# Two transformer layers with attention, routed top-two experts and gated experts

A Trainium2 kernel in raw Bass, and a series of changes to it. Each change is traced through the code, then its result is given.

The kernel walks 32 groups of 128 × 2 tokens through a software pipeline. `steps` runs steps -4 to 11 unrolled, 12 to 27 in a two-trip loop, and 28 to 35 unrolled, once per layer. In each step TensorE does the attention and router products, ScalarE copies and exponentiates, VectorE does statistics, softmax maxima and routing, gpsimd computes inverse deviations and sends or fetches rows by index, and the sync engine loads data. Between the layers, 72 expert tiles of 256 rows are loaded from `lists`, passed through their expert and stored in `louts`; layer 1 gathers them back and finishes with four gated experts. Each engine runs its own program, and counting semaphores such as `s_done`, `ln_rs`, `scattered` and `rows_out` order work between engines and DMAs.

## The inputs

The reference program's inputs, by name, type and shape:

~~~text
x: float32 [128, 64, 128]
ctx_1024: float32 [128, 64, 128]
mask_Bx1x1xS2_if1: int32 [128, 1, 1, 64]
g_xattn: float32 [2]
g_ffn: float32 [2]
L0_xattn_Wq: float32 [128, 128]
L0_xattn_bq: float32 [128]
L0_xattn_Wk: float32 [128, 128]
L0_xattn_bk: float32 [128]
L0_xattn_Wv: float32 [128, 128]
L0_xattn_bv: float32 [128]
L0_xattn_Wo: float32 [128, 128]
L0_xattn_bo: float32 [128]
L0_ffn_router_w: float32 [8, 128]
L0_ffn_W1: float32 [8, 128, 512]
L0_ffn_b1: float32 [8, 512]
L0_ffn_W2: float32 [8, 512, 128]
L0_ffn_b2: float32 [8, 128]
L1_xattn_Wv: float32 [8, 8]
L1_xattn_Wk: float32 [8, 8]
L1_xattn_Wq: float32 [8, 8]
L1_xattn_Wo: float32 [128, 128]
L1_xattn_bo: float32 [128]
L1_ffn_gate_w: float32 [128, 4]
L1_ffn_gate_b: float32 [4]
L1_ffn_dp_w1: float32 [128, 64]
L1_ffn_dp_b1: float32 [64]
L1_ffn_dp_w2: float32 [64, 1]
L1_ffn_dp_b2: float32 [1]
L1_ffn_ew1: float32 [4, 128, 256]
L1_ffn_eb1: float32 [4, 256]
L1_ffn_ew2: float32 [4, 256, 128]
L1_ffn_eb2: float32 [4, 128]
~~~

## The kernel

This version passes the check below. Parts that the changes do not touch are left out, as marked.

~~~python
import numpy as np
import concourse.bass as bass
from concourse import mybir
from contextlib import ExitStack
F32 = mybir.dt.float32
F32R = mybir.dt.float32r
BF16 = mybir.dt.bfloat16
I32 = mybir.dt.int32
ALU = mybir.AluOpType
ACT = mybir.ActivationFunctionType
AX = mybir.AxisListType.X
P = 128
B, S, DM = 128, 64, 128
H, DK = 16, 8
TOK = B * S
TILES = TOK // P
GROUPS = TILES // 2
GT = 2 * P
VW = 2 * DK + 2
E0, F0 = 8, 512
FB0 = F0 // P
E1, F1 = 4, 256
FB1 = F1 // P
CH = 512
HD1 = DM // 2
ET = 256
NT = 2 * TOK // ET + E0
RE = TOK + ET
EPS = 1e-5
BIG = 3e38
NEG = -1e20
SCALES = (DK ** -0.5, DM ** -0.5)
ROUND = 12582912.0
C_ID, C_TRI, C_IND = 0, 128, 256
C_BLK = 384
C_DESC = C_BLK + 4
C_BASE = C_DESC + E0
C_ROW = C_BASE + E0
C_THR = C_ROW + NT
C_TIE = C_THR + TOK // ET
C_ALL = C_TIE + E1 * E1
# ... lines 42 to 52 left out
    c[:, C_THR:C_THR + TOK // ET] = ET * np.arange(TOK // ET)
    c[:, C_TIE:C_ALL] = np.tril(np.ones((E1, E1)), -1).reshape(-1)
    return c
def at(u, k, mult=1, add=0, per=2):
    if isinstance(u, int):
        return mult * (per * u + k) + add
    return u * (per * mult) + (mult * k + add)
SETUP, LATE = 16 * 8, 16 * 15
STEPS = 8
LOOP0, LOOP1 = 12, 28
MAIN = GROUPS - STEPS
RB = 4
TAIL = {25: 28, 27: 30, 29: 32, 31: 34}
LAST_ROWS = {28: ((20, 0, 1), (21, 0)), 29: ((21, 1), (22, 0, 1)), 30: ((23, 0, 1), (24, 0)), 31: ((24, 1), (25, 0, 1)),
             32: ((26, 0, 1), (27, 0)), 33: ((27, 1), (28, 0, 1), (29, 0, 1)), 34: (), 35: ((30, 0, 1), (31, 0, 1))}
BLOCKS = MAIN // RB + len(TAIL)
ORDER = (2, 3, 0, 1)
def carry(touch, value):
    if not isinstance(value, int):
        touch()
class Group:
    def __init__(self, u, k, layer):
        self.u, self.k, self.layer, self.par = u, k, layer, k % 2
    def plus(self, d):
        return Group(self.u, self.k + d, self.layer)
    def real(self):
        return not isinstance(self.u, int) or 0 <= self.k < GROUPS
    def at(self, mult=1, add=0):
        return at(self.u, self.k, mult, add, STEPS)
    def count(self, mult=1, add=0):
        return at(self.u, self.k, mult, add + mult * GROUPS * self.layer, STEPS)
    def half_count(self):
        return self.u * (8 * STEPS) + 16 * (self.k // 2 + 1 + GROUPS // 2 * self.layer)
    def in_main(self):
        return not isinstance(self.u, int) or self.k < MAIN
    def ends_block(self):
        return self.k % RB == RB - 1 if self.in_main() else self.k % 2 == 1
    def slot_count(self, back=0):
        return self.u * 64 + 64 * (self.k // STEPS + 1 - back)
    def block(self, add=0):
        if self.in_main():
            return self.u * (STEPS // RB) + (self.k // RB + add)
        return MAIN // RB + (self.k - MAIN) // 2 + add
    def block_tiles(self):
        if self.in_main():
            return 2 * RB, self.u * (2 * STEPS) + 2 * RB * (self.k // RB)
        return 4, 2 * (self.k - 1)
def ln_step(g):
    return at(g.u, g.k, 1, 3 + g.layer * (GROUPS + 4), STEPS)
def wait(eng, sem, value):
    if not isinstance(value, int) or value > 0:
        eng.wait_ge(sem, value)
def build(nc, A, out):
    with ExitStack() as ctx:
        def sb(name, shape, dt=F32):
            return ctx.enter_context(nc.sbuf_tensor(name, shape, dt))
        def sem(name):
            return ctx.enter_context(nc.semaphore(name))
        ps_s = ctx.enter_context(nc.psum_tensor("ps_s", [P, 4, 512], F32))
        ps_p = ctx.enter_context(nc.psum_tensor("ps_p", [P, 2, 512], F32))
        ps_m = ctx.enter_context(nc.psum_tensor("ps_m", [P, 2, 512], F32))
# ... lines 114 to 154 left out
        PT = [sb(f"PT{i}", [P, 512]) for i in range(4)]
        rden = sb("rden", [P, 2, 8, 2])
        On = [sb(f"On{i}", [P, 2, DM]) for i in range(2)]
        OT = [sb(f"OT{i}", [P, GT]) for i in range(2)]
# ... lines 159 to 202 left out
        def part(col, n):
            return rounded[:, col:col + n]
# ... lines 205 to 208 left out
        def late(col, n):
            return xn3T[:, col:col + n]
        w2s = [late(F0 * i, F0) for i in range(2)]
        hT = [late(2 * F0 + FB0 * ET * i, FB0 * ET).rearrange("p (f t) -> p f t", f=FB0) for i in range(2)]
        EX = 2 * F0 + 2 * FB0 * ET
# ... lines 214 to 236 left out
        lists = nc.dram_tensor("lists", [E0 * RE, DM], F32, kind="Internal").ap()
        louts = nc.dram_tensor("louts", [NT * ET, DM], F32, kind="Internal").ap()
# ... lines 239 to 312 left out
        def steps(eng, layer, step):
            for s in range(-4, LOOP0):
                step(Group(0, s, layer))
            with eng.Fori(0, (LOOP1 - LOOP0) // STEPS) as u:
                for k in range(STEPS):
                    step(Group(u, LOOP0 + k, layer))
            for s in range(LOOP1, GROUPS + 4):
                step(Group(0, s, layer))
        def router_due(g, off, tail_off):
            b = g.plus(off)
            if b.real() and b.in_main() and b.ends_block():
                return b
            if isinstance(g.u, int):
                for end, at_step in TAIL.items():
                    if tail_off is not None and g.k == at_step + tail_off:
                        return Group(0, end, g.layer)
            return None
        def sl(t, n=1):
            return slice(t, t + n) if isinstance(t, int) else bass.ds(t, n)
        block = ctx.enter_context(nc.Block())
        @block.sync
        def _(sp):
            def load_ctx(g):
# ... lines 336 to 339 left out
                if g.layer == 1:
                    sp.wait_ge(s_done, g.count(4, -4))
                    sp.dma_start(mrow[g.par][:, :, :], negm[:, sl(g.at(2), 2), :]).then_inc(kbd_in[g.par], 16)
                    for h in range(H):
                        rows = slice(DK * h, DK * h + DK)
# ... lines 345 to 370 left out
            def step(g):
                if g.plus(2).real() and (g.layer or not isinstance(g.u, int) or g.k >= 0):
                    load_ctx(g.plus(2))
                if g.layer == 0 and isinstance(g.u, int) and g.k == 0:
                    for dst, src in ((w1a[:, :].rearrange("p (e f) -> p e f", e=E0), A["L0_ffn_W1"].rearrange("e d f -> d e f")),
                                     (w2a[:, :].rearrange("p (e f d) -> p (e f) d", e=E0, f=FB0),
                                      A["L0_ffn_W2"].rearrange("e (f p) d -> p (e f) d", p=P)),
                                     (b1a[:, :], A["b1a"]),
                                     (b2a, A["b2a"].partition_broadcast(P)),
                                     (c1[:, :], A["c1"]),
                                     (c2[:, :, :].rearrange("p e d -> p (e d)"), A["c2"].partition_broadcast(P))):
                        sp.dma_start(dst, src).then_inc(experts_in, 16)
# ... lines 383 to 385 left out
                n = sp.value_load(cnti[0:1, e:e + 1], min_val=0, max_val=TOK)
                sp.dma_start(lists[bass.ds(n + e * RE, ET), :].rearrange("(p b) d -> p (b d)", p=P),
                             zero[:, :]).then_inc(zeros_in, 16)
            sp.wait_ge(zeros_in, 16 * E0)
            sp.wait_ge(plan_ready, 1)
            for slot in scattered:
                sp.wait_ge(slot, 64 * GROUPS // STEPS)
            def load_rows(u, k):
                wait(sp, et_done, at(u, k, 1, -3, 4))
                r = sp.value_load(tri_row[0:1, sl(at(u, k, per=4))], min_val=0, max_val=E0 * RE - ET)
                sp.dma_start(xin[k % 4], lists[bass.ds(r, ET), :].rearrange("(t p) d -> p t d", p=P)).then_inc(
                    rows_in[k % 4], 16)
            def store_rows(u, k):
                sp.wait_ge(yo_ready, at(u, k, 1, 1, 4))
                sp.dma_start(louts[sl(at(u, k, ET, 0, 4), ET), :].rearrange("(t p) d -> p t d", p=P),
                             yo[k % 2]).then_inc(rows_out[k % 2], 16)
            for k in range(8):
                load_rows(0, k)
                if k >= 6:
                    store_rows(0, k - 6)
            with sp.Fori(2, NT // 4) as u:
                for k in range(4):
                    load_rows(u, k)
                    store_rows(u, k - 6)
            for k in range(NT - 6, NT):
                store_rows(0, k)
            sp.wait_ge(yo_ready, NT)
            for dst, src in ((v1.rearrange("p (e f) -> p e f", e=E1), A["L1_ffn_ew1"].rearrange("e d f -> d e f")),
                             (v2.rearrange("p (e f d) -> p (e f) d", e=E1, f=FB1),
                              A["L1_ffn_ew2"].rearrange("e (f p) d -> p (e f) d", p=P))):
                sp.dma_start(dst, src).then_inc(v_in, 16)
            sp.wait_ge(wo_scaled, 2)
            steps(sp, 1, step)
            ov = out.rearrange("(t p) d -> p t d", p=P)
            def store_out(c):
                sp.wait_ge(acc_y, c * (4 * E1) + 4 * E1)
                sp.dma_start(ov[:, sl(c * 4, 4), :], x[:, sl(c * 4, 4), :]).then_inc(out_st, 16)
            with sp.Fori(0, TILES // 4) as c:
                store_out(c)
            sp.wait_ge(out_st, 16 * (TILES // 4))
        @block.gpsimd
        def _(pool):
            def touch(i):
                nc.gpsimd.tensor_tensor(spare[:, i:i + 1], spare[:, 4:5], spare[:, 4:5], ALU.add)
            def inverse_deviations(g):
                if g.plus(-2).real():
                    pool.wait_ge(lnf_mv, g.plus(-2).count(2, 2))
                if g.plus(2).real():
                    pool.wait_ge(lnq_mv, g.plus(2).count(2, 2))
                nc.gpsimd.tensor_tensor(ve[:, :], mv[:, :, 1], eps4[:, :], ALU.add).then_inc(ln_ve, 1)
                pool.wait_ge(ln_ve, ln_step(g))
                nc.gpsimd.tensor_tensor(rs[:, :], ve[:, :], mhalf[:, :], ALU.pow).then_inc(ln_rs, 1)
            def rows_plus_constant(g):
                if g.layer == 0:
                    if isinstance(g.u, int) and g.k == 4:
                        pool.wait_ge(x_in1, 16)
                else:
                    pool.wait_ge(comb_done, g.at(2, 2))
                wait(pool, x1_ready, g.count(1, -1))
                nc.gpsimd.tensor_tensor(xc[g.par][:, :, :], x[:, sl(g.at(2), 2), :],
                                        orow[g.layer][:, :].unsqueeze(1).to_broadcast([P, 2, DM]),
                                        ALU.add).then_inc(xc_ready, 1)
            def scatter(g, slots):
                pool.wait_ge(pos_ready, g.block(1))
                pool.wait_ge(xn2_ready, g.count(2, 2))
                carry(lambda: touch(g.par), g.at())
                for slot in slots:
                    for t in range(2):
                        if g.in_main():
                            i = 2 * (g.k % RB) + t
                            where = pos[:, slot, i:i + 1]
                        else:
                            i = 2 * g.par + t
                            where = pos_end[:, (g.k - MAIN) // 2, slot, i:i + 1]
                        nc.gpsimd.indirect_dma_start(lists, bass.IndirectOffsetOnAxis(ap=where, axis=0),
                                                     xn2r[:, g.k % STEPS, t, :], None).then_inc(scattered[g.k % STEPS], 16)
            def gather(g):
                i = g.par
                wait(pool, comb_done, g.at(2, -2))
                carry(lambda: touch(2), g.at())
                nc.gpsimd.tensor_copy(gi[i][:, :].rearrange("p (s t) -> p s t", s=2),
                                      place[:, :, sl(g.at(2), 2)]).then_inc(gi_ready, 1)
                pool.wait_ge(gi_ready, g.at(1, 1))
                carry(lambda: touch(3), g.at())
                for s_ in range(2):
                    for t in range(2):
                        c = 2 * s_ + t
                        nc.gpsimd.indirect_dma_start(ysb[i][:, s_, t, :], None, louts,
                                                     bass.IndirectOffsetOnAxis(ap=gi[i][:, c:c + 1], axis=0)
                                                     ).then_inc(gathered[i], 16)
            def step(g):
                def have(d):
                    return g.plus(d).real()
                if have(-1):
                    rows_plus_constant(g.plus(-1))
                if have(-2) or have(2):
                    inverse_deviations(g)
                if g.layer == 0:
                    if isinstance(g.u, int) and g.k in LAST_ROWS:
                        for k, *slots in LAST_ROWS[g.k]:
                            scatter(Group(0, k, 0), slots)
                    elif have(-8):
                        scatter(g.plus(-8), (0, 1))
                elif have(4):
                    gather(g.plus(4))
            nc.gpsimd.memset(mask_in, 0.0).then_inc(mask_clear, 1)
            pool.wait_ge(setup_in, SETUP)
            pool.wait_ge(x_in0, 16)
            pool.wait_ge(orow_done, 1)
            steps(pool, 0, step)
            def low_weights(u, k):
                e = pool.value_load(tei[0:1, sl(at(u, k, per=4))], min_val=0, max_val=E0 - 1)
                pool.wait_ge(w1_ready, at(u, k, 2, 1, 4))
                touch(k % 4)
                nc.gpsimd.tensor_tensor(w1l[k % 2], w1a[:, bass.ds(e * F0, F0)], w1h[k % 2].bitcast(F32),
                                        ALU.subtract).then_inc(w1l_ready, 1)
            pool.wait_ge(plan_ready, 1)
            low_weights(0, 0)
            low_weights(0, 1)
            with pool.Fori(0, NT // 4 - 1) as u:
                for k in range(4):
                    low_weights(u, k + 2)
            for k in range(NT - 4, NT - 2):
                low_weights(0, k + 2)
            pool.wait_ge(rows_out[0], 16 * (NT // 2))
            pool.wait_ge(rows_out[1], 16 * (NT // 2))
            pool.wait_ge(place_ready, 1)
            pool.wait_ge(orow_done, 2)
            steps(pool, 1, step)
            def split(src, high, low, out_sem, number, spot=0):
                n = src.shape[1]
                none = zero[:, :].unsqueeze(1).to_broadcast([P, n // ET, ET])
                nc.gpsimd.tensor_tensor(high.rearrange("p (a b) -> p a b", b=ET), src.rearrange("p (a b) -> p a b", b=ET),
                                        none, ALU.add).then_inc(out_sem, 1)
                pool.wait_ge(out_sem, number)
                carry(lambda: touch(spot), number)
                nc.gpsimd.tensor_tensor(low, src, high.bitcast(F32), ALU.subtract).then_inc(out_sem, 1)
            pool.wait_ge(v_in, 16 * 2)
            split(v1, v1h, v1l, v1_split, 1)
            pool.wait_ge(xn2T_ready, 2 * GROUPS)
            def split_chunk(u, k):
                if not isinstance(u, int):
                    pool.wait_ge(h1_done, u * (4 * E1) + (2 * E1 * (k + 1 - 2)))
                    touch(k)
                split(xn3T[:, sl(at(u, k, CH), CH)], xh[k], xl[k], x_split, at(u, k, 2, 1), 2 + k)
            split_chunk(0, 0)
            split_chunk(0, 1)
            with pool.Fori(1, TOK // CH // 2) as u:
                split_chunk(u, 0)
                split_chunk(u, 1)
        @block.scalar
        def _(act):
            def copy(dst, src, bias=None):
                if bias is None:
                    return nc.scalar.activation(dst, src, ACT.Copy)
                return nc.scalar.activation(dst, src, ACT.Identity, bias=bias)
            def heads_out(g):
                act.wait_ge(ot_done, g.count(1, 1))
                wait(act, out_done, g.count(1, -1))
                copy(OT[g.par][:, :], bank6[:, 0:GT]).then_inc(ot_ready, 1)
            def tokens_in(g):
                act.wait_ge(xt_done, g.count(1, 1))
                wait(act, kq_done, g.count(1, -1))
                copy(xnT[g.par][:, :], bank7[:, 0:GT]).then_inc(xnT_ready, 1)
            def probs_out(g, c):
                act.wait_ge(pt_done, g.count(4, c + 1))
                wait(act, pv_done, g.count(4, c - 3))
                copy(PT[c][:, :], ps_p[:, c % 2, :]).then_inc(pt_ready, 1)
# ... lines 554 to 563 left out
            def keys_queries(g):
                act.wait_ge(kq_done, g.count(1, 1))
                wait(act, s_done, g.count(4, -4))
                if g.layer == 0:
                    copy(qT[g.par][:, :], kq_bank[:, GT:2 * GT], bcol[:, 0:1])
# ... lines 569 to 589 left out
            def step(g):
                def have(d):
                    return g.plus(d).real()
                def now(work, d, *more):
                    if have(d):
                        work(g.plus(d), *more)
                now(probs_out, -1, 0)
                now(tokens_in, 1)
                now(heads_out, -2)
                now(tokens2, -3)
                now(probs_out, -1, 1)
                now(probs_out, -1, 2)
                now(exps, 0, 2)
                if g.layer == 0:
                    now(probs_out, -1, 3)
                    now(exps, 0, 3)
                else:
                    now(exps, 0, 3)
                    now(probs_out, -1, 3)
                now(exps, 0, 0)
                now(exps, 0, 1)
                if g.layer == 0:
                    now(keys_queries, 1)
                    now(values, 1)
                else:
                    now(values, 1)
                    now(keys_queries, 1)
# ... lines 617 to 624 left out
            def high_rows(u, k):
                act.wait_ge(et_done, at(u, k, 1, 1, 4))
                wait(act, h_done, at(u, k, 2, -2, 4))
                copy(xinTh[k % 2], ps_p[:, k % 2, 0:ET]).then_inc(xinTh_ready, 1)
# ... lines 629 to 645 left out
            for k in range(NT - 4, NT):
                if k + 1 < NT:
                    high_rows(0, k + 1)
                gelu(0, k)
            act.wait_ge(rows_out[0], 16 * (NT // 2))
            act.wait_ge(rows_out[1], 16 * (NT // 2))
            steps(act, 1, step)
            act.wait_ge(ent_step, 2)
# ... lines 654 to 670 left out
        def _(dve):
            V = nc.vector
            def touch(i):
                V.memset(spare_v[:, i:i + 1], 0.0)
            def flat(ap):
                return ap.rearrange("p a d -> p (a d)")
            def statistics(g, slot, s_st):
                carry(lambda: touch(slot), g.at())
                for j in range(2):
                    V.bn_stats(st[:, slot + j, :], flat(x[:, sl(g.at(2, j)), :])).then_inc(s_st, 1)
            def moments(g, slot, s_st, s_mv, s_out):
                dve.wait_ge(s_st, g.count(2, 2))
                wait(dve, s_out, g.count(2, 0))
                carry(lambda: touch(slot + 1), g.at())
                for j in range(2):
                    V.bn_aggr(mv[:, slot + j, :], st[:, slot + j, :]).then_inc(s_mv, 1)
            def normalise(g, slot, dst, step_, s_out):
                dve.wait_ge(ln_rs, ln_step(step_))
                for j in range(2):
                    V.tensor_scalar(dst[:, j, :], flat(x[:, sl(g.at(2, j)), :]), mv[:, slot + j, 0:1],
                                    rs[:, slot + j:slot + j + 1], ALU.subtract, ALU.mult).then_inc(s_out, 1)
            def statistics_in(g):
                if g.layer == 0:
                    if isinstance(g.u, int) and g.k in (0, 4):
                        dve.wait_ge(x_in0 if g.k == 0 else x_in1, 16)
                else:
                    dve.wait_ge(comb_done, g.at(2, 2))
                wait(dve, lnq_mv, g.count(2, 0))
                statistics(g, 2, lnq_st)
            def normalise_in(g, step_):
                wait(dve, xt_done, g.count(1, -1))
                normalise(g, 2, xn[g.par], step_, xn_ready)
            def statistics_mid(g):
                dve.wait_ge(x1_ready, g.count(1, 1))
                wait(dve, lnf_mv, g.count(2, 0))
                statistics(g, 0, lnf_st)
# ... lines 707 to 718 left out
            def per_key(ap):
                return ap.rearrange("p (h k) -> p h k", k=S)
            def maximum(g, q):
                dve.wait_ge(s_done, g.count(4, ORDER.index(q) + 1))
                V.tensor_reduce(mx[g.par][:, q, :], per_key(ps_s[:, q, :]), AX, ALU.max).then_inc(max_done, 1)
            def subtract(g, q):
# ... lines 725 to 729 left out
            def high_maxima(g):
                dve.wait_ge(max_done, g.count(4, 2))
                wait(dve, exp_done, g.count(4, -4))
                V.tensor_copy(mxh[g.par][:, :, :], mx[g.par][:, 2:4, :]).then_inc(high_done, 1)
# ... lines 734 to 737 left out
            def heads_view(pr):
                return (bank7, bank6)[pr][:, 0:8 * VW].rearrange("p (j c) -> p j c", j=8)
# ... lines 740 to 754 left out
            ROUTE = 15
# ... lines 756 to 762 left out
            def ranked(m):
                return desc.unsqueeze(1).to_broadcast([P, m, E0])
            def per_tile(ap, m):
                return ap[:, 0:m].unsqueeze(2).to_broadcast([P, m, E0])
# ... lines 767 to 777 left out
            def second_choice(g):
                link = chain(route, g.block(0) * ROUTE + 5)
                m, tile0 = g.block_tiles()
                dve.wait_ge(route, g.block(0) * ROUTE + 5)
                link(V.scalar_tensor_tensor(dl2[:, 0:m, :], hot[:, 0, 0:m, :], -BIG, dlt[:, 0:m, :], ALU.mult, ALU.add))
                link(V.tensor_reduce(m2[:, 0:m], dl2[:, 0:m, :], AX, ALU.max))
                link(V.tensor_tensor(cand[:, 0:m, :], dl2[:, 0:m, :], per_tile(m2, m), ALU.is_equal))
                link(V.tensor_tensor(cand[:, 0:m, :], cand[:, 0:m, :], ranked(m), ALU.mult))
                V.tensor_reduce(top[:, 0:m], cand[:, 0:m, :], AX, ALU.max).then_inc(route, 1)
                V.tensor_copy(m2_all[:, sl(tile0, m)], m2[:, 0:m]).then_inc(place2, 1)
            def both_choices(g):
                link = chain(route, g.block(0) * ROUTE + 10)
                m, _ = g.block_tiles()
                dve.wait_ge(route, g.block(0) * ROUTE + 10)
                link(V.tensor_tensor(hot[:, 1, 0:m, :], ranked(m), per_tile(top, m), ALU.is_equal))
                V.tensor_tensor(hotb[:, 0:m, :], hot[:, 0, 0:m, :], hot[:, 1, 0:m, :], ALU.add).then_inc(hot_ready, 1)
                V.tensor_reduce(hsum[:, :], hot[:, :, 0:m, :].rearrange("p s t e -> p e s t"),
                                mybir.AxisListType.XY, ALU.add).then_inc(route, 1)
            def route_places(g):
                m, tile0 = g.block_tiles()
                dve.wait_ge(rk_done, g.block(1))
                V.tensor_tensor(rank[:, 0:m, :], rk_bank[:, 0:m * E0].rearrange("p (t e) -> p t e", t=m),
                                base.unsqueeze(1).to_broadcast([P, m, E0]), ALU.add).then_inc(rank_read, 1)
                dve.wait_ge(route, g.block(0) * ROUTE + 12)
                V.tensor_tensor(seen[:, :], seen[:, :], hsum[:, :], ALU.add).then_inc(route, 1)
                dve.wait_ge(rank_read, g.block(1))
                V.tensor_tensor(rsel[:, :, 0:m, :], hot[:, :, 0:m, :],
                                rank[:, 0:m, :].unsqueeze(1).to_broadcast([P, 2, m, E0]), ALU.mult).then_inc(route, 1)
                dve.wait_ge(route, g.block(0) * ROUTE + 14)
                V.tensor_copy(seenb[:, :], seen[:, :]).then_inc(seen_ready, 1)
                V.tensor_reduce(posf[:, :, 0:m], rsel[:, :, 0:m, :], AX, ALU.add).then_inc(route, 1)
                dve.wait_ge(route, g.block(0) * ROUTE + 15)
                if g.in_main():
                    for back in range(RB, 2 * RB):
                        if not isinstance(g.u, int) or g.k >= back:
                            m_ = g.plus(-back)
                            dve.wait_ge(scattered[m_.k % STEPS], m_.slot_count())
                    V.tensor_copy(pos[:, :, :], posf[:, :, :]).then_inc(pos_ready, 1)
                else:
                    V.tensor_copy(pos_end[:, (g.k - MAIN) // 2, :, :], posf[:, :, 0:m]).then_inc(pos_ready, 1)
                V.tensor_copy(pos_all[:, :, sl(tile0, m)], posf[:, :, 0:m])
            def gate_logits(g):
                lg = lg_bank[:, 0:2 * (E1 + HD1)].rearrange("p (t e) -> p t e", t=2)
                dve.wait_ge(lg_done, g.count(1, 1))
                V.tensor_tensor(gl[:, sl(g.at(2), 2), :], lg[:, :, 0:E1],
                                gb1[:, :].unsqueeze(1).to_broadcast([P, 2, E1]), ALU.add)
                V.tensor_tensor(t1[:, :, :], lg[:, :, E1:], db1[:, :].unsqueeze(1).to_broadcast([P, 2, HD1]),
# ... lines 825 to 829 left out
            def gate_depth(g):
                dve.wait_ge(gate_step, g.at(2, 1))
                V.tensor_reduce(z_all[:, sl(g.at(2), 2)], t2[:, :, :], AX, ALU.add).then_inc(gate_step, 1)
            def combine(g):
                dve.wait_ge(gathered[g.par], g.u * (32 * STEPS) + 64 * (g.k // 2 + 1))
                for s_ in range(2):
                    for t in range(2):
                        tile = flat(x[:, sl(g.at(2, t)), :])
                        V.scalar_tensor_tensor(tile, ysb[g.par][:, s_, t, :], flat(w_all[:, sl(g.at(2, t)), s_:s_ + 1]), tile,
                                               ALU.mult, ALU.add).then_inc((comb_step, comb_done)[s_], 1)
                    if s_ == 0:
                        dve.wait_ge(comb_step, g.at(2, 2))
            def step(g):
                def have(d):
                    return g.plus(d).real()
                def now(work, d, *more):
                    if have(d):
                        work(g.plus(d), *more)
                if g.layer == 0:
                    if isinstance(g.u, int) and g.k == 3:
                        layer1_constants()
                    block = router_due(g, -5, 1)
                    if block:
                        route_places(block)
                    now(statistics_in, 2)
                    now(maximum, 0, 2)
                    now(maximum, 0, 3)
                    now(high_maxima, 0)
                    now(maximum, 0, 0)
                    now(low_maxima, 0)
                    now(residual, -2)
                    now(maximum, 0, 1)
                    now(subtract, 0, 0)
                    now(subtract, 0, 1)
                    now(statistics_mid, -2)
                    now(moments, 2, 2, lnq_st, lnq_mv, xn_ready)
                    now(moments, -2, 0, lnf_st, lnf_mv, xn2_ready)
                    now(denominators, -1, 0)
                    block = router_due(g, -4, None)
                    if block:
                        second_choice(block)
                        both_choices(block)
                    now(heads, -1, 0)
                    now(denominators, -1, 1)
                    now(heads, -1, 1)
                    now(router_logits, -3)
                    now(normalise_in, 2, g)
                    now(normalise_mid, -2, g)
                    block = router_due(g, -3, 0)
                    if block:
                        first_choice(block)
                        if not block.in_main():
                            second_choice(block)
                            both_choices(block)
                else:
                    now(statistics_in, 2)
                    now(maximum, 0, 2)
# ... lines 887 to 903 left out
                    now(normalise_mid, -2, g)
                    now(gate_hidden, -3)
                    now(heads, -1, 1)
                    now(gate_depth, -3)
            def layer1_constants():
                dve.wait_ge(late_in, LATE)
                V.tensor_scalar(negm[:, :, :], maskn, 0, NEG, ALU.is_equal, ALU.mult)
                V.tensor_scalar(wo[1][:, :], wo[1][:, :], tg[:, 1:2], None, ALU.mult).then_inc(wo_scaled, 1)
                V.tensor_scalar(orow[1][:, :], bo[1][:, :], tg[:, 1:2], None, ALU.mult).then_inc(orow_done, 1)
            for i in range(2):
                V.memset(Vbd[i][:, :, :, :], 0.0)
            V.memset(ones[:, :], 1.0)
            V.memset(mhalf[:, :], -0.5)
            V.memset(eps4[:, :], EPS)
            V.memset(mv[:, :, :], 1.0)
            V.memset(spare[:, :], 0.0)
            V.memset(zero[:, :], 0.0)
            V.memset(seen[:, :], 0.0)
            V.memset(seenb[:, :], 0.0)
            V.memset(oneE[:, :], 1.0).then_inc(plan_step, 1)
            dve.wait_ge(plan_step, 1)
            for i in range(2):
                V.memset(Vbd[i][0:S, :, :, 2 * DK:2 * DK + 1], 1.0)
                V.memset(Vbd[i][S:P, :, :, 2 * DK + 1:VW], 1.0)
            dve.wait_ge(setup_in, SETUP)
            V.tensor_copy(tri[:, :], cst[:, C_TRI:C_TRI + P])
            V.tensor_scalar(bkm[:, :], blk, bcol[:, 1:2], None, ALU.mult)
            V.tensor_scalar(neg_id[:, :], ident, -1.0, None, ALU.mult)
            V.tensor_copy(ind[:, :], cst[:, C_IND:C_IND + P]).then_inc(consts_done, 1)
            dve.wait_ge(tanh_done, 1)
            V.tensor_scalar(wo[0][:, :], wo[0][:, :], tg[:, 0:1], None, ALU.mult).then_inc(wo_scaled, 1)
            dve.wait_ge(bv_done, 1)
            V.scalar_tensor_tensor(orow[0][:, :], bo[0][:, :], tg[:, 0:1], bank6[:, 0:DM],
# ... lines 937 to 945 left out
            link(V.tensor_tensor_scan(nend[:, :], oneE[:, :], ntl[0:1, :], 0.0, ALU.mult, ALU.add))
            link(V.tensor_scalar(nend[:, :], nend[:, :], float(ET), None, ALU.mult))
            link(V.tensor_scalar(jump[:, :], ntl[:, :], -float(ET), float(RE), ALU.mult, ALU.add))
            rows = cst[0:1, C_ROW:C_ROW + NT]
# ... lines 950 to 976 left out
            def expert_of(u, k):
                return dve.value_load(tei[0:1, sl(at(u, k, per=4))], min_val=0, max_val=E0 - 1)
            def stage_w1(u, k, e):
# ... lines 980 to 982 left out
                V.tensor_copy(b1s[k % 4][:, :], b1a[:, bass.ds(e * FB0, FB0)]).then_inc(w1_ready, 1)
                wait(dve, yo_ready, at(u, k, 1, -3, 4))
                V.tensor_copy(b2s[k % 4], b2a[:, bass.ds(e * DM, DM)]).then_inc(b2_ready, 1)
            def stage_w2(u, k, e):
                wait(dve, y_done, at(u, k, 1, -1, 4))
                V.tensor_copy(w2s[k % 2], w2a[:, bass.ds(e * F0, F0)]).then_inc(w2_ready, 1)
            def rows_turned(u, k):
                dve.wait_ge(xinTh_ready, at(u, k, 1, 1, 4))
                V.tensor_tensor(xinTl[k % 2], ps_p[:, k % 2, 0:ET], xinTh[k % 2].bitcast(F32), ALU.subtract).then_inc(xinT_ready, 1)
            def rows_made(u, k):
                i = k % 2
                dve.wait_ge(b2_ready, at(u, k, 1, 1, 4))
                dve.wait_ge(y_done, at(u, k, 1, 1, 4))
                wait(dve, rows_out[i], u * 32 + 16 * (k // 2))
                V.tensor_tensor(yo[i], ps_m[:, i, 0:ET].rearrange("p (t d) -> p t d", t=2),
                                b2s[k % 4].unsqueeze(1).to_broadcast([P, 2, DM]), ALU.add).then_inc(yo_ready, 1)
            def tile_step(u, k, first=False, more=True):
                if more:
# ... lines 1001 to 1027 left out
            def be(ap):
                return ap.unsqueeze(2).to_broadcast([P, TILES, E1])
# ... lines 1030 to 1052 left out
            link(V.tensor_tensor(we[:, :, :], we[:, :, :], be(gmx[:, :]), ALU.mult))
            V.tensor_scalar(we[:, :, :], we[:, :, :], tg[:, 3:4], None, ALU.mult).then_inc(gates_ready, 1)
            dve.wait_ge(gates_ready, 1)
            def add_expert(u, e):
                wait(dve, acc_y, u * 16 + 4 * e)
                for t in range(4):
                    tile = flat(x[:, sl(u * 4 + t), :])
                    V.scalar_tensor_tensor(tile, c2[:, e, :], flat(we[:, sl(u * 4 + t), e:e + 1]), tile,
                                           ALU.mult, ALU.add).then_inc(acc_b, 1)
                dve.wait_ge(y1_done, u * 4 + (e + 1))
                for t in range(4):
                    tile = flat(x[:, sl(u * 4 + t), :])
                    dve.wait_ge(acc_b, u * 16 + (4 * e + t + 1))
                    V.scalar_tensor_tensor(tile, ps_p[:, e % 2, DM * t:DM * (t + 1)], flat(we[:, sl(u * 4 + t), e:e + 1]), tile,
                                           ALU.mult, ALU.add).then_inc(acc_y, 1)
            with dve.Fori(0, TILES // 4) as u:
                for e in range(E1):
                    add_expert(u, e)
        @block.tensor
        def _(pe):
            mm, turn = nc.tensor.matmul, nc.tensor.transpose
            def heads_turned(g):
                bank_free(pe, 6, g.plus(2), "OT")
                pe.wait_ge(on_ready, g.count(2, 2))
                for t in range(2):
                    ins = turn(bank6[:, P * t:P * t + P], On[g.par][:, t, :], ident)
                ins.then_inc(ot_done, 1)
            def scores(g):
                if g.plus(-4).real():
                    pe.wait_ge(lg_read, g.plus(-4).count(1, 1))
                pe.wait_ge(kq_ready, g.count(1, 1))
                ranks_before = router_due(g, -5, 1) if g.layer == 0 else None
                if ranks_before:
                    pe.wait_ge(rank_read, ranks_before.block(1))
                wait(pe, exp_done, g.count(4, -3))
                pe.wait_ge(v_ready, g.count(1, 1))
                if g.layer == 1:
                    pe.wait_ge(kbd_in[g.par], g.u * (8 * (H + 1) * STEPS) + 16 * (H + 1) * (g.k // 2 + 1))
                    carry(lambda: mm(ps_s[:, 2, 0:1], ones[:, :], ones[:, 0:1], start=True, stop=True,
                                     skip_group_check=True), g.at())
                    for q in ORDER:
                        rows = slice(32 * q, 32 * q + 2)
                        mm(ps_s[:, q, :].rearrange("p (t h k) -> p t h k", t=2, h=4), ind[rows, :],
                           mrow[g.par][rows, :, :].unsqueeze(2).to_broadcast([2, 2, 4, S]),
                           start=True, stop=False, skip_group_check=True)
                for b in range(4):
                    for q in ORDER:
                        rows = slice(32 * q, 32 * q + 32)
                        ins = mm(ps_s[S * (b % 2):S * (b % 2) + S, q, GT * (b // 2):GT * (b // 2) + GT],
                                 qT[g.par][rows, S * b:S * b + S], Kbd[g.par][rows, b, :, :].rearrange("p h k -> p (h k)"),
                                 start=(g.layer == 0 and b < 2), stop=True, skip_group_check=True)
                        if b == 3:
                            ins.then_inc(s_done, 1)
            def less_maximum(g, q):
                pe.wait_ge(low_done, g.count(1, 1))
# ... lines 1108 to 1112 left out
            def tokens_turned(g):
                bank_free(pe, 7, g.plus(-1), "XT")
                pe.wait_ge(xn_ready, g.count(2, 2))
                for t in range(2):
# ... lines 1117 to 1177 left out
            def ranks(g, step_):
                m, _ = g.block_tiles()
                scores_read(pe, step_, 2)
                pe.wait_ge(hot_ready, g.block(1))
                wait(pe, seen_ready, g.block(0))
                o = rk_bank[:, 0:m * E0].rearrange("p (t e) -> p t e", t=m)
                mm(o, tri[:, :], hotb[:, 0:m, :], start=True, stop=False, skip_group_check=True)
                for i in range(1, m):
                    mm(o[:, i:, :], ones[:, :], hotb[:, 0:m - i, :], start=False, stop=False, skip_group_check=True)
                mm(o, ones[:, :], seenb[:, :].unsqueeze(1).to_broadcast([P, m, E0]), start=False, stop=True,
                   skip_group_check=True).then_inc(rk_done, 1)
# ... lines 1189 to 1194 left out
            def step(g):
                def now(work, d, *more):
                    if g.plus(d).real():
                        work(g.plus(d), *more)
                if g.layer == 0 and isinstance(g.u, int) and g.k == 3:
                    pe.wait_ge(late_in, LATE)
                if g.layer == 0:
                    now(probs_turned, -1, 0)
                    now(heads_turned, -2)
                    now(probs_turned, -1, 1)
                    now(tokens_turned, 1)
                    now(scores, 0)
                    now(tokens2_turned, -3)
                    now(project_out, -2)
                    now(probs_turned, -1, 2)
                    now(probs_turned, -1, 3)
                    now(probs_by_values, -1, 0)
                    now(less_maximum, 0, 2)
                    now(probs_by_values, -1, 1)
                    now(less_maximum, 0, 3)
                    now(probs_by_values, -1, 2)
                    now(keys_queries, 1)
                    now(probs_by_values, -1, 3)
                    now(logits, -3)
                    now(values, 1)
                    block = router_due(g, -4, 0)
                    if block:
                        ranks(block, g)
                else:
                    now(keep_clock, -1, 0, 1)
                    now(probs_turned, -1, 0)
                    now(scores, 0)
                    now(tokens_turned, 1)
                    now(probs_turned, -1, 1)
                    now(heads_turned, -2)
                    now(tokens2_turned, -3)
                    now(project_out, -2)
                    now(probs_turned, -1, 2)
                    now(probs_by_values, -1, 0)
                    now(probs_turned, -1, 3)
                    now(probs_by_values, -1, 1)
                    now(less_maximum, 0, 2)
                    now(less_maximum, 0, 3)
                    now(probs_by_values, -1, 2)
                    now(logits, -3)
                    now(values, 1)
                    now(probs_by_values, -1, 3)
                    now(keys_queries, 1)
# ... lines 1243 to 1270 left out
            def rows_made(u, k):
                i = k % 2
                pe.wait_ge(w2_ready, at(u, k, 1, 1, 4))
                pe.wait_ge(gelu_done, at(u, k, FB0, FB0, 4))
                wait(pe, yo_ready, at(u, k, 1, -1, 4))
                for t in range(2):
                    for f in range(FB0):
# ... lines 1278 to 1295 left out
            for k in range(NT - 4, NT + 1):
                tile_step(0, k)
            pe.wait_ge(yo_ready, NT)
            pe.wait_ge(wo_scaled, 2)
            mm(bank6[:, 0:DM], wq[1][:, :], wk[1][:, :], start=True, stop=True).then_inc(folded_done, 1)
# ... lines 1301 to 1339 left out
def kernel(**inputs):
# ... lines 1341 to 1370 left out
    ins = {n: nc.dram_tensor(f"in_{n}", v.shape, mybir.dt.from_np(v.dtype), kind="ExternalInput").ap()
           for n, v in arrays.items()}
    out = nc.dram_tensor("out", (TOK, DM), F32, kind="ExternalOutput").ap()
# ... lines 1374 to 1377 left out
~~~

## The check

Each version is built for the chip and then run in the instruction-level simulator with its race detector on. The run must end, and the outputs must be finite and agree with the reference within bounds. A version can fail by a data race (a PSUM bank conflict among them), a semaphore race, a deadlock, NaN or inf, wrong values, a read of memory that it has not written, or a refusal by the build. The simulator fills memory that was never written with NaN and refuses most reads of bytes that still belong to an earlier tile.

## Change 1, to the kernel above

This one passes the check and is taken as given; a later change starts from it.

~~~diff
--- before.py
+++ after.py
@@ -62,9 +62,8 @@
 LOOP0, LOOP1 = 12, 28
 MAIN = GROUPS - STEPS
 RB = 4
-TAIL = {25: 28, 27: 30, 29: 32, 31: 34}
-LAST_ROWS = {28: ((20, 0, 1), (21, 0)), 29: ((21, 1), (22, 0, 1)), 30: ((23, 0, 1), (24, 0)), 31: ((24, 1), (25, 0, 1)),
-             32: ((26, 0, 1), (27, 0)), 33: ((27, 1), (28, 0, 1), (29, 0, 1)), 34: (), 35: ((30, 0, 1), (31, 0, 1))}
+TAIL = {25: 29, 27: 31, 29: 33, 31: 34}
+LAST_ROWS = {29: (20,), 30: (21, 22), 31: (23, 24), 32: (25, 26), 33: (27,), 34: (28, 29), 35: (30, 31)}
 BLOCKS = MAIN // RB + len(TAIL)
 ORDER = (2, 3, 0, 1)
 def carry(touch, value):
@@ -395,20 +394,11 @@
                 r = sp.value_load(tri_row[0:1, sl(at(u, k, per=4))], min_val=0, max_val=E0 * RE - ET)
                 sp.dma_start(xin[k % 4], lists[bass.ds(r, ET), :].rearrange("(t p) d -> p t d", p=P)).then_inc(
                     rows_in[k % 4], 16)
-            def store_rows(u, k):
-                sp.wait_ge(yo_ready, at(u, k, 1, 1, 4))
-                sp.dma_start(louts[sl(at(u, k, ET, 0, 4), ET), :].rearrange("(t p) d -> p t d", p=P),
-                             yo[k % 2]).then_inc(rows_out[k % 2], 16)
-            for k in range(8):
+            for k in range(4):
                 load_rows(0, k)
-                if k >= 6:
-                    store_rows(0, k - 6)
-            with sp.Fori(2, NT // 4) as u:
+            with sp.Fori(1, NT // 4) as u:
                 for k in range(4):
                     load_rows(u, k)
-                    store_rows(u, k - 6)
-            for k in range(NT - 6, NT):
-                store_rows(0, k)
             sp.wait_ge(yo_ready, NT)
             for dst, src in ((v1.rearrange("p (e f) -> p e f", e=E1), A["L1_ffn_ew1"].rearrange("e d f -> d e f")),
                              (v2.rearrange("p (e f d) -> p (e f) d", e=E1, f=FB1),
@@ -445,11 +435,11 @@
                 nc.gpsimd.tensor_tensor(xc[g.par][:, :, :], x[:, sl(g.at(2), 2), :],
                                         orow[g.layer][:, :].unsqueeze(1).to_broadcast([P, 2, DM]),
                                         ALU.add).then_inc(xc_ready, 1)
-            def scatter(g, slots):
+            def scatter(g):
                 pool.wait_ge(pos_ready, g.block(1))
                 pool.wait_ge(xn2_ready, g.count(2, 2))
                 carry(lambda: touch(g.par), g.at())
-                for slot in slots:
+                for slot in range(2):
                     for t in range(2):
                         if g.in_main():
                             i = 2 * (g.k % RB) + t
@@ -476,23 +466,29 @@
             def step(g):
                 def have(d):
                     return g.plus(d).real()
-                if have(-1):
+                if g.layer == 0:
+                    if isinstance(g.u, int) and g.k in LAST_ROWS:
+                        for k in LAST_ROWS[g.k]:
+                            scatter(Group(0, k, 0))
+                    elif have(-9):
+                        scatter(g.plus(-9))
+                if g.layer == 1 and have(4):
+                    gather(g.plus(4))
+                if g.layer == 1 and have(-1):
                     rows_plus_constant(g.plus(-1))
                 if have(-2) or have(2):
                     inverse_deviations(g)
-                if g.layer == 0:
-                    if isinstance(g.u, int) and g.k in LAST_ROWS:
-                        for k, *slots in LAST_ROWS[g.k]:
-                            scatter(Group(0, k, 0), slots)
-                    elif have(-8):
-                        scatter(g.plus(-8), (0, 1))
-                elif have(4):
-                    gather(g.plus(4))
+                if g.layer == 0 and have(-1):
+                    rows_plus_constant(g.plus(-1))
             nc.gpsimd.memset(mask_in, 0.0).then_inc(mask_clear, 1)
             pool.wait_ge(setup_in, SETUP)
             pool.wait_ge(x_in0, 16)
             pool.wait_ge(orow_done, 1)
             steps(pool, 0, step)
+            def store_rows(u, k):
+                pool.wait_ge(yo_ready, at(u, k, 1, 1, 4))
+                pool.dma_start(louts[sl(at(u, k, ET, 0, 4), ET), :].rearrange("(t p) d -> p t d", p=P),
+                               yo[k % 2]).then_inc(rows_out[k % 2], 16)
             def low_weights(u, k):
                 e = pool.value_load(tei[0:1, sl(at(u, k, per=4))], min_val=0, max_val=E0 - 1)
                 pool.wait_ge(w1_ready, at(u, k, 2, 1, 4))
@@ -505,8 +501,11 @@
             with pool.Fori(0, NT // 4 - 1) as u:
                 for k in range(4):
                     low_weights(u, k + 2)
-            for k in range(NT - 4, NT - 2):
-                low_weights(0, k + 2)
+                    store_rows(u, k)
+            for k in range(NT - 4, NT):
+                if k + 2 < NT:
+                    low_weights(0, k + 2)
+                store_rows(0, k)
             pool.wait_ge(rows_out[0], 16 * (NT // 2))
             pool.wait_ge(rows_out[1], 16 * (NT // 2))
             pool.wait_ge(place_ready, 1)
@@ -848,9 +847,12 @@
                 if g.layer == 0:
                     if isinstance(g.u, int) and g.k == 3:
                         layer1_constants()
-                    block = router_due(g, -5, 1)
+                    block = router_due(g, -6, 1)
                     if block:
                         route_places(block)
+                    block = router_due(g, -5, None)
+                    if block:
+                        both_choices(block)
                     now(statistics_in, 2)
                     now(maximum, 0, 2)
                     now(maximum, 0, 3)
@@ -868,7 +870,6 @@
                     block = router_due(g, -4, None)
                     if block:
                         second_choice(block)
-                        both_choices(block)
                     now(heads, -1, 0)
                     now(denominators, -1, 1)
                     now(heads, -1, 1)
@@ -1081,7 +1082,7 @@
                 if g.plus(-4).real():
                     pe.wait_ge(lg_read, g.plus(-4).count(1, 1))
                 pe.wait_ge(kq_ready, g.count(1, 1))
-                ranks_before = router_due(g, -5, 1) if g.layer == 0 else None
+                ranks_before = router_due(g, -6, 1) if g.layer == 0 else None
                 if ranks_before:
                     pe.wait_ge(rank_read, ranks_before.block(1))
                 wait(pe, exp_done, g.count(4, -3))
@@ -1217,7 +1218,7 @@
                     now(probs_by_values, -1, 3)
                     now(logits, -3)
                     now(values, 1)
-                    block = router_due(g, -4, 0)
+                    block = router_due(g, -5, 0)
                     if block:
                         ranks(block, g)
                 else:
~~~

## Change 2, on top of change 1

~~~diff
--- before.py
+++ after.py
@@ -463,6 +463,9 @@
                         nc.gpsimd.indirect_dma_start(ysb[i][:, s_, t, :], None, louts,
                                                      bass.IndirectOffsetOnAxis(ap=gi[i][:, c:c + 1], axis=0)
                                                      ).then_inc(gathered[i], 16)
+            def apart_from_scores(g):
+                if g.real():
+                    pool.wait_ge(s_done, g.count(4, 4))
             def step(g):
                 def have(d):
                     return g.plus(d).real()
@@ -471,8 +474,10 @@
                         for k in LAST_ROWS[g.k]:
                             scatter(Group(0, k, 0))
                     elif have(-9):
+                        apart_from_scores(g)
                         scatter(g.plus(-9))
                 if g.layer == 1 and have(4):
+                    apart_from_scores(g)
                     gather(g.plus(4))
                 if g.layer == 1 and have(-1):
                     rows_plus_constant(g.plus(-1))
~~~

The change makes the gpsimd engine wait for all four `s_done` counts of group `g` before `scatter(g.plus(-9))` in layer 0 and before `gather(g.plus(4))` in layer 1. Two things are to be checked: whether layer 1's `scores(g)` can finish without that `gather` or later gpsimd work, and whether layer 0's `scores(g)` can finish without that `scatter` or the `inverse_deviations` behind it.

`scores` adds one to `s_done` on the `b == 3` matmul of each of four `q`, so group g raises it to 4(g+1), plus 128 in layer 1; `g.count(4, 4)` is that number. In layer 1 only `keep_clock` and `probs_turned` of group g-1 precede `scores(g)` in TensorE's step. `kq_ready` and `v_ready` for g belong to step g-1, sync called `load_ctx` for g at step g-2, and `exp_done` asks for one exponential of g-1. `steps` starts at -4, so Vector step g-1 combines nothing past group g+3, gathered at gpsimd step g-1. Neither the gather of g+4 nor later gpsimd work is needed.

In layer 0 `tokens_turned` of g+1 comes before `scores(g)`. Its rows come from `normalise_in` in Vector step g-1, which needs `ln_rs` at g+2, posted by `inverse_deviations` of step g-1. `route_places` posts `rank_read` after `rk_done` from TensorE step g-1; its later `scattered` waits reach only group g-10, sent at gpsimd step g-1.

The new waits close no circle, and a wait removes no existing order.

Verdict: it passes the check.

Result: the version passed the check.

## Change 3, to the kernel above

~~~diff
--- before.py
+++ after.py
@@ -913,8 +913,6 @@
             for i in range(2):
                 V.memset(Vbd[i][:, :, :, :], 0.0)
             V.memset(ones[:, :], 1.0)
-            V.memset(mhalf[:, :], -0.5)
-            V.memset(eps4[:, :], EPS)
             V.memset(mv[:, :, :], 1.0)
             V.memset(spare[:, :], 0.0)
             V.memset(zero[:, :], 0.0)
@@ -1081,7 +1079,7 @@
                 if g.plus(-4).real():
                     pe.wait_ge(lg_read, g.plus(-4).count(1, 1))
                 pe.wait_ge(kq_ready, g.count(1, 1))
-                ranks_before = router_due(g, -5, 1) if g.layer == 0 else None
+                ranks_before = router_due(g, -6, 1) if g.layer == 0 else None
                 if ranks_before:
                     pe.wait_ge(rank_read, ranks_before.block(1))
                 wait(pe, exp_done, g.count(4, -3))
@@ -1217,7 +1215,7 @@
                     now(probs_by_values, -1, 3)
                     now(logits, -3)
                     now(values, 1)
-                    block = router_due(g, -4, 0)
+                    block = router_due(g, -5, 0)
                     if block:
                         ranks(block, g)
                 else:
~~~

The change removes the memsets of `mhalf` and `eps4`, and moves `ranks` and the `rank_read` wait in `scores` one step later for main blocks. Two things are to be checked: whether `ranks` can post `rk_done` without Vector work that follows `route_places` in the same step, and whether `mhalf` and `eps4` are written before `inverse_deviations` reads them.

`route_places` stays at `router_due(g, -5, 1)`, so the block ending at group 3 is placed at the head of Vector step 8, where it waits for `rk_done` at 1. `ranks` for that block now stands at the end of TensorE step 8, behind `now(less_maximum, 0, 2)`, which waits for `low_done` at 9. `low_maxima` of group 8 follows `route_places` in Vector step 8. Vector waits for TensorE and TensorE for Vector, so step 8 is a deadlock.

gpsimd meets the second place ten steps sooner. `inverse_deviations` first runs at step -2, when `have(2)` is true for group 0. Once `lnq_mv` is 2 it adds `eps4` to `mv[:, :, 1]`, and then raises the sum to `mhalf`. `V.memset(mv[:, :, :], 1.0)` remains, but the memsets that put `EPS` and -0.5 into the other two operands are gone.

The add therefore reads `eps4` before anything has been stored there, which the check refuses, and step 8 is never reached. On a chip the epsilon and the exponent would be missing as well.

Verdict: it reads memory that it has not written, or goes out of bounds.

Result: the version read memory that it had not written, or went out of bounds.

~~~text
RuntimeError: Attempt to read data for sbuf tensor eps4 (id: 83) accessed memory that's uninitialized
~~~

## Change 4, to the kernel above

This one passes the check and is taken as given; later changes start from it.

~~~diff
--- before.py
+++ after.py
@@ -493,6 +493,10 @@
             pool.wait_ge(x_in0, 16)
             pool.wait_ge(orow_done, 1)
             steps(pool, 0, step)
+            def store_rows(u, k):
+                pool.wait_ge(yo_ready, at(u, k, 1, 1, 4))
+                pool.dma_start(louts[sl(at(u, k, ET, 0, 4), ET), :].rearrange("(t p) d -> p t d", p=P),
+                               yo[k % 2]).then_inc(rows_out[k % 2], 16)
             def low_weights(u, k):
                 e = pool.value_load(tei[0:1, sl(at(u, k, per=4))], min_val=0, max_val=E0 - 1)
                 pool.wait_ge(w1_ready, at(u, k, 2, 1, 4))
~~~

## Change 5, on top of change 4

~~~diff
--- before.py
+++ after.py
@@ -509,8 +509,11 @@
             with pool.Fori(0, NT // 4 - 1) as u:
                 for k in range(4):
                     low_weights(u, k + 2)
-            for k in range(NT - 4, NT - 2):
-                low_weights(0, k + 2)
+                    store_rows(u, k)
+            for k in range(NT - 4, NT):
+                if k + 2 < NT:
+                    low_weights(0, k + 2)
+                store_rows(0, k)
             pool.wait_ge(rows_out[0], 16 * (NT // 2))
             pool.wait_ge(rows_out[1], 16 * (NT // 2))
             pool.wait_ge(place_ready, 1)
~~~

The change calls the gpsimd program's `store_rows(u, k)` for all `NT` tiles, after `low_weights(u, k + 2)` where there is such a tile, and leaves the sync program as it is. Two things are to be checked: whether `rows_out[k % 2]` rises by the 16 per tile that its waiters count on, and whether each `louts` tile has one unordered writer at most and `yo[k % 2]` stays unchanged until every read of it ends.

The sync program stores 2 tiles in its first loop, 16 × 4 in its `Fori`, and 6 afterwards: all 72. The gpsimd program now stores 17 × 4 plus 4, again all 72. Each store adds 16, so a tile raises `rows_out[k % 2]` by 32, and each semaphore ends at 1152 where the waiters ask for `16 * (NT // 2)`, which is 576. Vector's `rows_made` for tile 2 asks for 16, which one of tile 0's two stores can supply alone.

For tile 0 both functions name the same `louts` rows 0 to 255 and the same `yo[0]`. Each waits only for `yo_ready` at 1; neither waits for the other's `rows_out[0]`. One copy is on sync's hardware queue, the other on gpsimd's software queue, and the Trainium skill's "DMA: Bandwidth & Descriptors" leaves only a waited completion semaphore to order them. The two writes of `louts` race.

A second fault follows: `rows_made` may refill `yo[0]` while the other store still reads it. That refill also needs `y_done` at 3 and `rows_out[0]` at 16, so the paired writes can meet before it.

Verdict: it fails with a data race.

Result: the version failed with a data race.

~~~text
RaceCondition: Single-core race (core 0)
WRITE(louts) without proper synchronization with prior op WRITE(louts) that updates rows_out0 to 16, but this WRITE only waited on rows_out0 >= 0. Both are SDMA packets (numbered per (queue, engine) ring, over the whole run, in the order their producers registered them): prior is packets on HWDGE queue of SP (qSPDynamicHW) engines 0,1,2,3,4,5,6,7,8,9,10,11,12,13,14,15 (#77 on engine 0); current is packets on SWDGE queue 0 (qPoolDynamic) engines 0,1,2,3,4,5,6,7,8,9,10,11,12,13,14,15 (#128 on engine 0): different DMA queues, and nothing but a waited semaphore orders packets across queues. Remedy [cut]
[cut]
~~~
